# A change to a kernel

A Trainium2 kernel in raw Bass. Each change is traced through the code before it is run; then its result is given, and at the end why.

## The inputs

The reference program's inputs, by name, type and shape:

~~~text
x: float32 [8, 512, 512]
condB_theta: float32 [8]
condB_phi: float32 [8]
condB_t: float32 [8]
condB_safetyscore: float32 [8]
condB_gatescore: float32 [8]
L1_cond_W1: float32 [128, 512]
L1_cond_b1: float32 [512]
L1_cond_W2: float32 [512, 512]
L1_cond_b2: float32 [512]
L1_cond_Wsc: float32 [512, 512]
L1_cond_bsc: float32 [512]
L1_cond_Wsh: float32 [512, 512]
L1_cond_bsh: float32 [512]
L1_cond_gamma: float32 [512, 512]
L1_cond_beta: float32 [512, 512]
L1_cond_W_in: float32 [512, 512]
L1_cond_b_in: float32 [512]
L1_cond_W_out: float32 [512, 512]
L1_cond_b_out: float32 [512]
L2_cond_U: float32 [512, 32]
L2_cond_V: float32 [512, 32]
L2_cond_safety_bias: float32 [512]
L2_cond_gate_w1: float32 [128, 512]
L2_cond_gate_b1: float32 [128]
L2_cond_gate_w2: float32 [1, 128]
L2_cond_gate_b2: float32 [1]
L2_cond_resp_w: float32 [512, 32]
L2_cond_resp_b: float32 [512]
L3_cond_Wq: float32 [512, 512]
L3_cond_bq: float32 [512]
L3_cond_Wk: float32 [512, 512]
L3_cond_bk: float32 [512]
L3_cond_Wv: float32 [512, 512]
L3_cond_bv: float32 [512]
L3_cond_Wo: float32 [512, 512]
L3_cond_bo: float32 [512]
L3_cond_W1: float32 [512, 2048]
L3_cond_b1: float32 [2048]
L3_cond_W2: float32 [2048, 512]
L3_cond_b2: float32 [512]
L3_cond_gamma1: float32 [512]
L3_cond_beta1: float32 [512]
L3_cond_gamma2: float32 [512]
L3_cond_beta2: float32 [512]
~~~

## The kernel

This version passes the check below. Parts that the changes do not touch are left out, as marked.

~~~python
import itertools
from contextlib import ExitStack
import numpy as np
import concourse.bass as bass
import concourse.mybir as mybir
from concourse.alu_op_type import AluOpType as ALU
F32 = mybir.dt.float32
F32R = mybir.dt.float32r
ACT = mybir.ActivationFunctionType
P = 128
B, S, D = 8, 512, 512
J = D // P
T = S // P
H, DH = 16, 32
HG = P // DH
G = H // HG
R = 32
FF = 2048
M = FF // P
PAIRS = B // 2
LN_EPS = 1e-5
GS_EPS = 1e-8
MASKED = -1e30
INV_SQRT_DH = float(1.0 / np.sqrt(DH))
TWO_PI = 2.0 * np.pi
TWO_PI_1 = 6.28125
TWO_PI_2 = float(np.float32(np.round((TWO_PI - TWO_PI_1) * 2.0**21) / 2.0**21))
TWO_PI_3 = float(TWO_PI - TWO_PI_1 - TWO_PI_2)
ROUND = 12582912.0
SIN_MAX = 3.1415925
SMALLS = [
    ("t", B), ("theta", B), ("phi", B), ("safety", B), ("gate", B), ("freq", 1),
    ("quarter", 5 * B), ("half_pi", 5 * B), ("t_b1", J), ("t_b2", J), ("b_sc", J), ("b_sh", J),
    ("b_in", J), ("b_out", J), ("gate_b1", 1), ("gate_w2", 1), ("gate_b2", 1), ("safety_bias", J),
    ("resp_b", J), ("bq", G), ("bk", G), ("bv", G), ("bo", J), ("b1", M), ("b2", J),
    ("gamma1", J), ("beta1", J), ("gamma2", J), ("beta2", J),
]
SMALL_AT, _n = {}, 0
for _name, _width in SMALLS:
    SMALL_AT[_name] = (_n, _width)
    _n += _width
N_SMALLS = _n
CT, ST_, NST, CP, SP_, NSP, SCALE, SHIFT = 0, 1, 2, 3, 4, 5, 6, 6 + J
N_PA = 6 + 2 * J
STRENGTH, GATE, GATE_1, GB2 = 0, 1, 2, 3
N_PB = 3 + J
def small(smalls, name, col=None):
    at, width = SMALL_AT[name]
    return smalls[:, at:at + width] if col is None else smalls[:, at + col:at + col + 1]
def aligned(address):
    return -(-address // 32) * 32
def sample_at(ap, b):
    return ap[bass.ds(b, 1), :, :, :].rearrange("b p j t -> (b p) j t")
def three_pass(pe, out, hi_lo_pairs, start=True, stop=True):
    n = len(hi_lo_pairs)
    for k, (w_hi, w_lo, x_hi, x_lo) in enumerate(hi_lo_pairs):
        pe.matmul(out, w_hi, x_hi, start=start and k == 0, stop=False)
        pe.matmul(out, w_hi, x_lo, start=False, stop=False)
        last = pe.matmul(out, w_lo, x_hi, start=False, stop=stop and k == n - 1)
    return last
def wait_apart(eng, sem, value, waited):
    eng.wait_ge(sem, value)
    eng.sem_inc(waited, 1)
SEQ = [(0, 0)] + [block for b in range(B) for block in ([(0, b + 1)] if b + 1 < B else []) + [(1, b)]]
AT = {block: n for n, block in enumerate(SEQ)}
XSLOTS, ZSLOTS, HSLOTS, PSLOTS = 4, 3, 3, 6
QKV_HI, QKV_LO = (0, 2, 5), (1, 3, 4)
MEAN_OF = 1.0 / (S * D)
STATS = ([[(1, 0, 0), (1, 1, 3)], [(2, 0, 0), (2, 1, 3), (3, 0, 5), (3, 1, 7)]]
         + [[(n + 2, 0, (0, 4)[n % 2]), (n + 2, 1, (3, 7)[n % 2])] for n in range(2, 2 * B - 3)]
         + [[], [(2 * B - 1, 0, 0), (2 * B - 1, 1, 3)], []])
def modulation_phase(nc, io, keep, psum):
    smalls, ident, pa = keep["smalls"], keep["ident"], keep["pa"]
    with ExitStack() as ctx:
        def sb(name, shape, dt=F32):
            return ctx.enter_context(nc.sbuf_tensor("a_" + name, shape, dt))
        def sem(name):
            return nc.alloc_semaphore("a_" + name)
        flat = lambda a: a.rearrange("p j s -> p (j s)")
        x = [keep["samples"][:, 0, :, :], keep["samples"][:, 1, :, :], keep["tokens"][:], keep["result"][:]]
        z = [sb(f"z{n}", [P, J, S])[:] for n in range(ZSLOTS)]
        z2 = z[2]
        third = sb("hl", [P, 2 * J, S], F32R)
        hi, lo = ([a[:, J * part:J * (part + 1), :] for a in (keep["normed"], keep["stack"][0], third)] for part in range(2))
        angle, turns, sines = sb("angle", [P, 5 * B]), sb("turns", [P, 5 * B]), sb("sines", [P, 5 * B])
        wt1 = keep["raw"][:, 5, 2, :].rearrange("p (j k) -> p j k", j=J)
        junk = flat(keep["raw"][:, 5, 0:2, :]).bitcast(mybir.dt.bfloat16)
        wt2, wsc, wsh = (keep["raw"][:, n, :, :].rearrange("p j (a k) -> p j a k", a=J) for n in range(3))
        h1, h2, pick = sb("h1", [P, J, DH]), sb("h2", [P, J, DH]), sb("pick", [P, B])
        spread_out = [z2[:, n, :] for n in range(3)]
        raw_in, raw_out = keep["raw"][:, 3, :, :], keep["raw"][:, 4, :, :]
        w_hi = [keep["w_in_hi"], keep["w_out_hi"]]
        w_lo = [keep["w_in_lo"], keep["w_out_lo"]]
        whole = lambda w: w[:].rearrange("p j a k -> p (j a k)") if not isinstance(w, bass.AP) else w.rearrange("p j a k -> p (j a k)")
        to_nmean, to_var = (keep["raw"][:, 5, 3, n * P:(n + 1) * P] for n in range(2))
        sums, ssq = sb("sums", [P, 2 * B, J]), sb("ssq", [P, 2 * B])
        nmean, var, inv = sb("nmean", [P, 2 * B]), sb("var", [P, 2 * B]), sb("inv", [P, 2 * B])
        eps = sb("eps", [P, 1])
        gs_x, gs_gram, gs_inv = keep["gs_x"], keep["gs_gram"], keep["gs_inv"]
        gs_a, gs_t = keep["gs_state"][:, 0, :], keep["gs_state"][:, 1, :]
        gs_half, root, norm = sb("gs_half", [2 * R, 1]), sb("gs_root", [2 * R, 1]), sb("gs_norm", [2 * R, 1])
        row, square, excess, cut_a, cut_t = sb("gs_row", [2 * R, R]), *(sb("gs_" + n, [2 * R, 1]) for n in ("square", "excess", "cut_a", "cut_t"))
        small_ld, uv_ld = sem("small_ld"), sem("uv_ld")
        tw_ld = [sem(f"tw_ld{n}") for n in range(4)]
        win_ld, wout_ld, gamma_ld, beta_ld = sem("win_ld"), sem("wout_ld"), sem("gamma_ld"), sem("beta_ld")
        x_ld, stored = ([sem(f"{n}{s}") for s in range(XSLOTS)] for n in ("x_ld", "stored"))
        ident_made, consts_made = sem("ident_made"), sem("consts_made")
        angles, mlp_act = sem("angles"), sem("mlp_act")
        t_full, h2_set, pa_made = sem("t_full"), sem("h2_set"), sem("pa_made")
        out_act, out_dve = sem("out_act"), sem("out_dve")
        w_hi_set, w_lo_set = sem("w_hi_set"), sem("w_lo_set")
        cross, rotated = sem("cross"), sem("rotated")
        mean_full, nmean_set, squared, var_full, inv_set = (sem(n) for n in ("mean_full", "nmean_set", "squared", "var_full", "inv_set"))
        centred, shifted, silu, hi_set = sem("centred"), sem("shifted"), sem("silu"), sem("hi_set")
        lo_set, var_set = sem("lo_set"), sem("var_set")
        product, biased, result = sem("product"), sem("biased"), sem("result")
        gs_full, gs_set, gs_row, gs_root, gs_norms, gs_chain, gs_t_made = (
            sem("gs_" + n) for n in ("full", "set", "row", "root", "norms", "chain", "t_made"))
        bank = lambda u: psum[:, u % PSLOTS, :]
        stat_bank, gs_bank = psum[:, 6, :], psum[:, 7, :]
        t_bank = lambda k: psum[:, 2 + k, :]
        def freed(eng, u):
            st, b = SEQ[u // J]
            eng.wait_ge((biased, result)[st], J * b + u % J + 1)
        block = ctx.enter_context(nc.Block())
        @block.sync
        def _(sp):
            sp.dma_start(smalls[:], io["smalls"]).then_inc(small_ld, 16)
            sp.dma_start(gs_x[:], io["uv"]).then_inc(uv_ld, 16)
            sp.dma_start(wt1, io["t_w1"]).then_inc(tw_ld[0], 16)
            sp.dma_start(x[0], sample_at(io["x"], 0)).then_inc(x_ld[0], 16)
            sp.dma_start(wt2, io["t_w2"]).then_inc(tw_ld[1], 16)
            sp.dma_start(wsc, io["w_sc"]).then_inc(tw_ld[2], 16)
            sp.dma_start(wsh, io["w_sh"]).then_inc(tw_ld[3], 16)
            sp.dma_start(keep["gamma_t"][:], io["gamma_t"]).then_inc(gamma_ld, 16)
            sp.dma_start(keep["beta_t"][:], io["beta_t"]).then_inc(beta_ld, 16)
            sp.dma_start(raw_in, io["w_in"]).then_inc(win_ld, 16)
            sp.dma_start(x[1], sample_at(io["x"], 1)).then_inc(x_ld[1], 16)
            sp.dma_start(raw_out, io["w_out"]).then_inc(wout_ld, 16)
            for b in (2, 3):
                sp.dma_start(x[b], sample_at(io["x"], b)).then_inc(x_ld[b], 16)
            sp.wait_ge(t_full, 5)
            sp.wait_ge(w_lo_set, 2)
            for n, w in enumerate(("wq", "wk", "wv")):
                sp.dma_start(keep["raw"][:, QKV_LO[n], :, :], io[w]).then_inc(keep["w_ld"][n], 16)
            for b in range(B):
                s = b % XSLOTS
                sp.wait_ge(result, J * (b + 1))
                sp.dma_start(sample_at(io["x1"], b), x[s]).then_inc(stored[s], 16)
                if b + XSLOTS < B:
                    sp.wait_ge(stored[s], 16)
                    sp.dma_start(x[s], sample_at(io["x"], b + XSLOTS)).then_inc(x_ld[s], 16)
            for s in range(XSLOTS):
                sp.wait_ge(stored[s], 16 * (B // XSLOTS))
        @block.gpsimd
        def _(pool):
            pool.memset(to_nmean, -MEAN_OF).then_inc(consts_made, 1)
            pool.memset(to_var, MEAN_OF).then_inc(consts_made, 1)
            pool.memset(eps[:], LN_EPS / MEAN_OF / P).then_inc(consts_made, 1)
            pool.memset(h1[:], 0.0)
            pool.memset(h2[:], 0.0).then_inc(consts_made, 1)
            pool.memset(gs_half[:], 0.5).then_inc(gs_t_made, 1)
            def gs_length(i):
                pool.wait_ge(gs_row, i + 1)
                pool.tensor_tensor(root[:], row[:, i:i + 1], gs_half[:], ALU.pow).then_inc(gs_root, 1)
                pool.wait_ge(gs_root, i + 1)
                pool.tensor_scalar(norm[:], root[:], GS_EPS, None, ALU.add).then_inc(gs_norms, 1)
            def deviation(n):
                pool.wait_ge(var_set, n + 1)
                pool.tensor_tensor(inv[:, n:n + 1], var[:, n:n + 1], keep["minus_half"][:, 0:1], ALU.pow).then_inc(inv_set, 1)
            pool.memset(ident[:], 0.0).then_inc(ident_made, 1)
            pool.memset(keep["minus_half"][:], -0.5).then_inc(consts_made, 1)
            pool.wait_ge(consts_made, 5)
            pool.wait_ge(ident_made, 1)
            pool.affine_select(out=ident[:], in_=ident[:], compare_op=ALU.not_equal, fill=1.0, base=0,
                               pattern=[[-1, P]], channel_multiplier=1).then_inc(ident_made, 1)
            pool.wait_ge(ident_made, 2)
            pool.tensor_tensor(pick[:], ident[:, 0:B], ident[:, DH:DH + B], ALU.add).then_inc(ident_made, 1)
            for j in (2, 3):
                pool.wait_ge(ident_made, j + 1)
                pool.tensor_tensor(pick[:], pick[:], ident[:, j * DH:j * DH + B], ALU.add).then_inc(ident_made, 1)
            pool.wait_ge(ident_made, 5)
            pool.tensor_tensor(gs_t, ident[0:2 * R, 0:R], ident[0:2 * R, R:2 * R], ALU.add).then_inc(gs_t_made, 1)
            pool.wait_ge(gs_t_made, 2)
            left = iter(range(R))
            def gs_lengths(count=1):
                for i in itertools.islice(left, count):
                    gs_length(i)
            deviation(0)
            deviation(1)
            gs_lengths()
            for k in range(B + 1):
                first, second = AT.get((1, k)), AT.get((0, k + 2))
                if first is not None:
                    gs_lengths()
                    deviation(first)
                gs_lengths(3 if k else 1)
                if second is not None:
                    deviation(second)
                gs_lengths(1 if k else 0)
        @block.vector
        def _(dve):
            done, left = [0], iter(range(R))
            def chain(ins):
                done[0] += 1
                ins.then_inc(angles, 1)
                dve.wait_ge(angles, done[0])
            def gs_first():
                dve.wait_ge(gs_full, 1)
                dve.tensor_copy(gs_gram[:], gs_bank[0:2 * R, 0:R])
                dve.tensor_copy(gs_a, gs_bank[0:2 * R, 0:R]).then_inc(gs_set, 1)
                dve.wait_ge(gs_t_made, 2)
                gs_row_of(0)
            def gs_row_of(i):
                dve.wait_ge(gs_set, 2 * i + 1)
                dve.transpose(row[:], gs_a[:, i:i + 1].to_broadcast([2 * R, R])).then_inc(gs_row, 1)
            def gs_step():
                for i in itertools.islice(left, 1):
                    seen = 5 * i
                    dve.wait_ge(gs_norms, i + 1)
                    dve.reciprocal(gs_inv[:, i:i + 1], norm[:]).then_inc(gs_chain, 1)
                    if i + 1 < R:
                        dve.wait_ge(gs_chain, seen + 1)
                        dve.tensor_tensor(square[:], gs_inv[:, i:i + 1], gs_inv[:, i:i + 1], ALU.mult).then_inc(gs_chain, 1)
                        dve.wait_ge(gs_chain, seen + 2)
                        dve.tensor_scalar(excess[:], row[:, i:i + 1], square[:], 2.0, ALU.mult, ALU.subtract).then_inc(gs_chain, 1)
                        dve.tensor_scalar(cut_t[:], gs_t[:, i:i + 1], square[:], -1.0, ALU.mult, ALU.mult).then_inc(gs_chain, 1)
                        dve.wait_ge(gs_chain, seen + 3)
                        dve.tensor_scalar(cut_a[:], gs_a[:, i:i + 1], excess[:], square[:], ALU.mult, ALU.mult).then_inc(gs_chain, 1)
                        dve.wait_ge(gs_chain, seen + 5)
                        behind = slice(i + 1, R)
                        for part, cut in ((gs_a, cut_a), (gs_t, cut_t)):
                            dve.scalar_tensor_tensor(part[:, behind], row[:, behind], cut[:], part[:, behind], ALU.mult, ALU.add).then_inc(gs_set, 1)
                        gs_row_of(i + 1)
            def rotate(b, half):
                n, s = AT[0, b], b % XSLOTS
                c = (CT, CP)[half]
                dve.wait_ge(x_ld[s], 16 * (b // XSLOTS + 1))
                dve.wait_ge(cross, J * b + 2 * half + 2)
                xs = flat(x[s][:, 2 * half:2 * half + 2, :])
                dve.scalar_tensor_tensor(xs, xs, pa[:, b, c:c + 1], flat(z[n % ZSLOTS][:, 2 * half:2 * half + 2, :]),
                                         ALU.mult, ALU.add, accum_out=sums[:, n, half:half + 1]).then_inc(rotated, 1)
            def mean(n):
                width = (2, J)[SEQ[n][0]]
                dve.wait_ge(mean_full, n + 1)
                dve.tensor_reduce(nmean[:, n:n + 1], stat_bank[:, 0:width], mybir.AxisListType.X, ALU.add).then_inc(nmean_set, 1)
            def centre(n):
                st, b = SEQ[n]
                src = z[n % ZSLOTS] if st else x[b % XSLOTS]
                dve.wait_ge(nmean_set, n + 1)
                if st:
                    dve.wait_ge(squared, n + 1)
                else:
                    dve.wait_ge(rotated, 2 * b + 2)
                for half in range(2):
                    at = slice(2 * half, 2 * half + 2)
                    dve.scalar_tensor_tensor(flat(z[n % ZSLOTS][:, at, :]), flat(src[:, at, :]), nmean[:, n:n + 1],
                                             flat(keep["gamma_t"][:, at, :]), ALU.add, ALU.mult).then_inc(centred, 1)
            def spread(n):
                dve.wait_ge(var_full, n + 1)
                dve.tensor_copy(var[:, n:n + 1], stat_bank[:, J:J + 1]).then_inc(var_set, 1)
            def shift(n, *halves):
                dve.wait_ge(inv_set, n + 1)
                for half in halves or (0, 1):
                    zs = flat(z[n % ZSLOTS][:, 2 * half:2 * half + 2, :])
                    dve.wait_ge(centred, 2 * n + half + 1)
                    dve.scalar_tensor_tensor(zs, zs, inv[:, n:n + 1], flat(keep["beta_t"][:, 2 * half:2 * half + 2, :]),
                                             ALU.mult, ALU.add).then_inc(shifted, 1)
            def low(n, *halves):
                for half in halves or (0, 1):
                    at = slice(2 * half, 2 * half + 2)
                    dve.wait_ge(hi_set, J * n + 2 * half + 2)
                    dve.tensor_tensor(flat(lo[n % HSLOTS][:, at, :]), flat(z[n % ZSLOTS][:, at, :]),
                                      flat(hi[n % HSLOTS][:, at, :]).bitcast(F32), ALU.subtract).then_inc(lo_set, 1)
            def finish(b, jo):
                dve.wait_ge(product, J * AT[1, b] + jo + 1)
                xs = x[b % XSLOTS][:, jo, :]
                dve.scalar_tensor_tensor(xs, bank(J * AT[1, b] + jo), small(smalls, "b_out", jo), xs, ALU.add, ALU.add,
                                         accum_out=keep["pooled"][:, b, jo:jo + 1]).then_inc(result, 1)
            def weight_split(k, raw):
                dve.tensor_copy(whole(w_hi[k]), raw).then_inc(w_hi_set, 1)
                weight_low(k, whole(w_lo[k]), raw, whole(w_hi[k]))
            def weight_low(k, out, raw, high):
                dve.wait_ge(w_hi_set, k + 1)
                dve.tensor_tensor(out, raw, high.bitcast(F32), ALU.subtract).then_inc(w_lo_set, 1)
            dve.wait_ge(small_ld, 16)
            dve.tensor_scalar(angle[:, 0:B], small(smalls, "t"), 5000.0, small(smalls, "freq"), ALU.mult, ALU.mult)
            dve.tensor_copy(angle[:, B:2 * B], small(smalls, "theta"))
            dve.tensor_copy(angle[:, 2 * B:3 * B], small(smalls, "theta"))
            dve.tensor_copy(angle[:, 3 * B:4 * B], small(smalls, "phi"))
            chain(dve.tensor_copy(angle[:, 4 * B:5 * B], small(smalls, "phi")))
            chain(dve.scalar_tensor_tensor(turns[:], angle[:], 1.0 / TWO_PI, small(smalls, "quarter"), ALU.mult, ALU.add))
            chain(dve.tensor_scalar(turns[:], turns[:], ROUND, None, ALU.add))
            chain(dve.tensor_scalar(turns[:], turns[:], -ROUND, None, ALU.add))
            for step in (TWO_PI_1, TWO_PI_2, TWO_PI_3):
                chain(dve.scalar_tensor_tensor(angle[:], turns[:], -step, angle[:], ALU.mult, ALU.add))
            chain(dve.tensor_tensor(angle[:], angle[:], small(smalls, "half_pi"), ALU.add))
            chain(dve.tensor_scalar(angle[:], angle[:], SIN_MAX, -SIN_MAX, ALU.min, ALU.max))
            dve.wait_ge(mlp_act, 1)
            sine = lambda k: sines[:, k * B:(k + 1) * B]
            dve.tensor_copy(pa[:, :, ST_], sine(1))
            dve.tensor_scalar(pa[:, :, NST], sine(1), -1.0, None, ALU.mult)
            dve.tensor_copy(pa[:, :, CT], sine(2))
            dve.tensor_copy(pa[:, :, SP_], sine(3))
            dve.tensor_scalar(pa[:, :, NSP], sine(3), -1.0, None, ALU.mult)
            dve.tensor_copy(pa[:, :, CP], sine(4)).then_inc(angles, 1)
            dve.wait_ge(angles, 10)
            rotate(0, 0)
            dve.wait_ge(t_full, 3)
            dve.wait_ge(consts_made, 4)
            dve.tensor_tensor(h2[:, :, 0:B], t_bank(0)[:, 0:J * B].rearrange("p (j b) -> p j b", j=J),
                              small(smalls, "t_b2").unsqueeze(2).to_broadcast([P, J, B]), ALU.add).then_inc(h2_set, 1)
            rotate(0, 1)
            mean(0)
            dve.wait_ge(t_full, 4)
            dve.tensor_copy(spread_out[2], t_bank(3)).then_inc(out_dve, 1)
            dve.wait_ge(gamma_ld, 16)
            centre(0)
            spread(0)
            dve.wait_ge(t_full, 5)
            for k, col, b_name in ((0, SCALE, "b_sc"), (1, SHIFT, "b_sh")):
                dve.tensor_tensor(pa[:, :, col:col + J].rearrange("p b j -> p j b"),
                                  t_bank(k)[:, 0:J * B].rearrange("p (j b) -> p j b", j=J),
                                  small(smalls, b_name).unsqueeze(2).to_broadcast([P, J, B]), ALU.add).then_inc(pa_made, 1)
            dve.wait_ge(beta_ld, 16)
            shift(0)
            dve.wait_ge(win_ld, 16)
            weight_split(0, flat(raw_in))
            low(0)
            rotate(1, 0)
            rotate(1, 1)
            mean(1)
            centre(1)
            spread(1)
            shift(1)
            dve.wait_ge(wout_ld, 16)
            weight_split(1, flat(raw_out))
            low(1)
            gs_first()
            for k in range(B + 1):
                first, second = AT.get((1, k)), AT.get((0, k + 2))
                prev = AT.get((0, k + 1)) if k else None
                if prev is not None:
                    shift(prev, 0)
                if first is not None:
                    mean(first)
                if prev is not None:
                    shift(prev, 1)
                if first is not None:
                    gs_step()
                    centre(first)
                    spread(first)
                if k:
                    finish(k - 1, 0)
                else:
                    rotate(2, 0)
                    rotate(2, 1)
                gs_step()
                if prev is not None:
                    low(prev, 0)
                if first is not None:
                    shift(first, 0)
                if prev is not None:
                    low(prev, 1)
                if first is not None:
                    shift(first, 1)
                if k:
                    finish(k - 1, 1)
                    gs_step()
                if k == B - 1:
                    low(first)
                if k:
                    finish(k - 1, 2)
                if k and second is not None:
                    rotate(k + 2, 0)
                    rotate(k + 2, 1)
                if k:
                    finish(k - 1, 3)
                    gs_step()
                if first is not None and second is not None or k == B - 2:
                    low(first, 0)
                if second is not None:
                    mean(second)
                    centre(second)
                if first is not None and second is not None or k == B - 2:
                    low(first, 1)
                if second is not None:
                    spread(second)
                if k:
                    gs_step()
        @block.scalar
        def _(act):
            def crosses(b, half):
                n, s = AT[0, b], b % XSLOTS
                act.wait_ge(x_ld[s], 16 * (b // XSLOTS + 1))
                if n >= ZSLOTS:
                    act.wait_ge(lo_set, 2 * (n - ZSLOTS + 1))
                for j, c in ((0, ST_), (1, NST)) if half == 0 else ((2, SP_), (3, NSP)):
                    act.activation(z[n % ZSLOTS][:, j, :], x[s][:, j ^ 1, :], ACT.Copy, scale=pa[:, b, c:c + 1]).then_inc(cross, 1)
            def squares(n):
                st, b = SEQ[n]
                act.wait_ge(nmean_set, n + 1)
                if st == 0:
                    act.wait_ge(rotated, 2 * b + 2)
                else:
                    act.wait_ge(biased, J * (b + 1))
                act.activation(junk, flat(z[n % ZSLOTS] if st else x[b % XSLOTS]), ACT.Square, bias=nmean[:, n:n + 1],
                               accum_out=ssq[:, n:n + 1]).then_inc(squared, 1)
            def silu_high(n, j):
                b, zs = SEQ[n][1], z[n % ZSLOTS][:, j, :]
                act.wait_ge(shifted, 2 * n + j // 2 + 1)
                act.activation(zs, zs, ACT.Silu, bias=pa[:, b, SHIFT + j:SHIFT + j + 1],
                               scale=pa[:, b, SCALE + j:SCALE + j + 1]).then_inc(silu, 1)
                act.wait_ge(silu, J * n + j + 1)
                if j == 0 and n >= HSLOTS:
                    act.wait_ge(product, J * (n - HSLOTS + 1))
                act.activation(hi[n % HSLOTS][:, j, :], zs, ACT.Copy).then_inc(hi_set, 1)
            def bias(b, jo):
                n = AT[1, b]
                act.wait_ge(product, J * AT[0, b] + jo + 1)
                if jo == 0 and n >= ZSLOTS:
                    act.wait_ge(lo_set, 2 * (n - ZSLOTS + 1))
                act.activation(z[n % ZSLOTS][:, jo, :], bank(J * AT[0, b] + jo), ACT.Identity, bias=small(smalls, "b_in", jo),
                               accum_out=sums[:, n, jo:jo + 1]).then_inc(biased, 1)
            act.wait_ge(angles, 9)
            act.activation(sines[:], angle[:], ACT.Sin).then_inc(mlp_act, 1)
            act.wait_ge(t_full, 1)
            act.wait_ge(consts_made, 4)
            for j in range(J):
                ins = act.activation(h1[:, j, 0:B], t_bank(0)[:, j * B:(j + 1) * B], ACT.Silu, bias=small(smalls, "t_b1", j))
            ins.then_inc(mlp_act, 1)
            act.wait_ge(angles, 10)
            crosses(0, 0)
            act.wait_ge(t_full, 2)
            act.activation(spread_out[0], t_bank(1), ACT.Copy).then_inc(out_act, 1)
            crosses(0, 1)
            act.wait_ge(t_full, 4)
            act.activation(spread_out[1], t_bank(2), ACT.Copy).then_inc(out_act, 1)
            squares(0)
            act.wait_ge(pa_made, 2)
            for j in range(J):
                silu_high(0, j)
            crosses(1, 0)
            crosses(1, 1)
            squares(1)
            bias(0, 0)
            bias(0, 1)
            silu_high(1, 0)
            silu_high(1, 1)
            bias(0, 2)
            silu_high(1, 2)
            silu_high(1, 3)
            bias(0, 3)
            for k in range(B + 1):
                first, second = AT.get((1, k)), AT.get((0, k + 2))
                prev = AT.get((0, k + 1)) if k else None
                evac = k + 1 < B
                if first is not None:
                    squares(first)
                if prev is not None:
                    for j in range(J):
                        silu_high(prev, j)
                if second is not None:
                    crosses(k + 2, 0)
                    crosses(k + 2, 1)
                if first is not None:
                    silu_high(first, 0)
                    silu_high(first, 1)
                if evac:
                    bias(k + 1, 0)
                if first is not None:
                    silu_high(first, 2)
                    silu_high(first, 3)
                if evac:
                    bias(k + 1, 1)
                if second is not None:
                    squares(second)
                if evac:
                    bias(k + 1, 2)
                    bias(k + 1, 3)
        @block.tensor
        def _(pe):
            def mean(n):
                st, b = SEQ[n]
                if n:
                    pe.wait_ge(inv_set, n)
                if st:
                    pe.wait_ge(biased, J * (b + 1))
                else:
                    pe.wait_ge(rotated, 2 * b + 2)
                width = (2, J)[st]
                pe.matmul(stat_bank[:, 0:width], to_nmean, sums[:, n, 0:width], start=True, stop=True).then_inc(mean_full, 1)
            def variance(n):
                pe.wait_ge(squared, n + 1)
                pe.matmul(stat_bank[:, J:J + 1], to_var, ssq[:, n:n + 1], start=True, stop=False)
                pe.matmul(stat_bank[:, J:J + 1], to_var, eps[:], start=False, stop=True).then_inc(var_full, 1)
            def gs_products():
                pe.wait_ge(uv_ld, 16)
                for h in range(2):
                    for j in range(J):
                        last = pe.matmul(gs_bank[h * R:(h + 1) * R, 0:R], gs_x[:, h, :, j], gs_x[:, h, :, j], start=j == 0,
                                         stop=j == J - 1, tile_position=(0, h * R))
                last.then_inc(gs_full, 1)
            def half_tile(n, jo, half):
                st, u = SEQ[n][0], J * n + jo
                if half == 0 and u >= PSLOTS:
                    freed(pe, u - PSLOTS)
                for j in (2 * half, 2 * half + 1):
                    if jo == 0 and j % 2 == 0:
                        pe.wait_ge(lo_set, 2 * n + half + 1)
                    last = three_pass(pe, bank(u), [(w_hi[st][:, j, jo, :], w_lo[st][:, j, jo, :], hi[n % HSLOTS][:, j, :],
                                                     lo[n % HSLOTS][:, j, :])], start=j == 0, stop=j == J - 1)
                if half:
                    last.then_inc(product, 1)
            gs_products()
            pe.wait_ge(consts_made, 3)
            pe.wait_ge(tw_ld[0], 16)
            pe.wait_ge(mlp_act, 1)
            for j in range(J):
                last = pe.matmul(t_bank(0)[:, j * B:(j + 1) * B], wt1[:, j, :], sines[:, 0:B], start=True, stop=True)
            last.then_inc(t_full, 1)
            def in_rows(k, w, h):
                for j in range(J):
                    last = pe.matmul(t_bank(k)[j * DH:(j + 1) * DH, :], h[:, j, :], w[:, j, :, :].rearrange("p a k -> p (a k)"),
                                     start=True, stop=True, tile_position=(0, j * DH))
                return last
            def in_columns(k, rows):
                for jo in range(J):
                    last = pe.matmul(t_bank(k)[:, jo * B:(jo + 1) * B], rows[:, jo * P:(jo + 1) * P], pick[:], start=True, stop=True)
                return last
            pe.wait_ge(tw_ld[1], 16)
            pe.wait_ge(mlp_act, 2)
            in_rows(1, wt2, h1).then_inc(t_full, 1)
            pe.wait_ge(out_act, 1)
            pe.wait_ge(ident_made, 5)
            in_columns(0, spread_out[0]).then_inc(t_full, 1)
            mean(0)
            pe.wait_ge(h2_set, 1)
            pe.wait_ge(tw_ld[2], 16)
            in_rows(2, wsc, h2)
            pe.wait_ge(tw_ld[3], 16)
            in_rows(3, wsh, h2).then_inc(t_full, 1)
            pe.wait_ge(out_act, 2)
            in_columns(0, spread_out[1])
            pe.wait_ge(out_dve, 1)
            in_columns(1, spread_out[2]).then_inc(t_full, 1)
            variance(0)
            pe.wait_ge(w_lo_set, 1)
            for n in range(2 * B):
                st, b = SEQ[n]
                if n == AT[1, 0]:
                    pe.wait_ge(w_lo_set, 2)
                for at in range(2 * J):
                    half_tile(n, at // 2, at % 2)
                    for block_n, kind, when in STATS[n]:
                        if at == when:
                            (mean, variance)[kind](block_n)
GROUPS = G * B
SLOTS = range(-G - 1, GROUPS + G)
STEPS = 12
AFTER = B
U_TILES = ((T - 1,), (T - 2, 0), (1,))
UNITS = HG * len(U_TILES)
ROWS_AT = [P * t * (t + 1) // 2 for t in range(T)]
WIDTH = P * T * (T + 1) // 2
KEYS_AT = {0: 0, 1: S, 3: 2 * S - P, 2: 2 * S}
CTX_ORDER = (0, 1, 3, 2)
TURNS = [((0,), (0,)), ((0,), (1, 3)), ((1,), (0,)), ((1,), (1, 3)), ((0, 1), (2,)),
         ((2,), (0,)), ((2,), (1, 3)), ((3,), (0,)), ((3,), (1, 3)), ((2, 3), (2,))]
TURN_AT = (5, 6, 8, 9, 10, 11, 12, 14, 15, 16)
TURN_IN = {at % STEPS: k for k, at in enumerate(TURN_AT)}
TURNS_BY_DVE = {0: (0, 3, 6, 11), 1: (0, 3, 6, 11), 2: (0, 3, 5, 6, 9, 11), 3: (0, 3, 6, 11)}
V_LATER = (1, 3, 2)
def present(*samples):
    return all(0 <= b < B for b in samples)
def turn_at(n, u):
    k = TURN_IN.get(u)
    m = None if k is None else n - TURN_AT[k] // STEPS
    return (m, k) if k is not None and 0 <= m < GROUPS else None
def values_in(n):
    b, g = divmod(n, G)
    if g == 3 and present(b + 1):
        return b + 1, (0,) + (V_LATER if b + 1 == 0 else ())
    return b, (V_LATER if g == 0 and b and present(b) else ())
# ... lines 585 to 612 left out
def exps_until(n, u):
    return T * HG * n + T * (u // len(U_TILES)) + sum(len(t) for t in U_TILES[:u % len(U_TILES) + 1])
def attention_phase(nc, io, keep, psum):
    smalls, ident, pb, pooled = keep["smalls"], keep["ident"], keep["pb"], keep["pooled"]
    with ExitStack() as ctx:
        def sb(name, shape, dt=F32):
            return ctx.enter_context(nc.sbuf_tensor("b_" + name, shape, dt))
        def sem(name):
            return ctx.enter_context(nc.semaphore("b_" + name))
# ... lines 622 to 683 left out
        def wait_full(eng, name):
            eng.wait_ge(pj_full, PJ[name] + 1)
        def wait_taken(eng, name):
            who, count = PJ_TAKEN[PJ[name]]
            eng.wait_ge({"act": pj_act, "dve": pj_dve}[who], count)
        def wait_context(eng, n, j):
            eng.wait_ge(v_done, T * n + CTX_ORDER.index(j) + 1)
        def wait_stack(eng, n, heads):
            for h in heads:
                eng.wait_ge(stack_ld[h], 16 * 3 * (n + 1))
        def turn_out(eng, m, k, taken):
            heads, tiles = TURNS[k]
            if m:
                wait_context(eng, m - 1, tiles[-1])
            eng.wait_ge(t_full, len(TURNS) * m + k + 1)
            at, width = KEYS_AT[tiles[0]], S // len(heads)
            out = turned[:, heads[0]:heads[-1] + 1, at:at + width]
            return out, tn(m, k).rearrange("p (h q) -> p h q", h=len(heads))
        def dve_turns(n, u):
            return u in TURNS_BY_DVE[n % G]
# ... lines 704 to 714 left out
            def stack_rows(n):
                if n >= 2:
                    sp.wait_ge(s_full, UNITS * (n - 1))
                wait_taken(sp, ("k", *divmod(n, G)))
                for h in range(HG):
                    for row, (a, step) in enumerate(((1, 1), (0, 2), (1, 2))):
                        sp.dma_start(stack[n % 2][row * DH:(row + 1) * DH, 2 * h:2 * h + 2, :].bitcast(F32),
                                     qk[h * DH:(h + 1) * DH, a:a + step + 1:step, :]).then_inc(stack_ld[h], 16)
            def steered_out(b):
                wait_taken(sp, ("st", b, J - 1))
                sp.dma_start(sample_at(io["x2"], b), x[:]).then_inc(x2_st, 16)
            def sample_in(b):
                wait_full(sp, ("tin", b - 1, T - 1))
                sp.wait_ge(x2_st, 16 * b)
                sp.dma_start(x[:], sample_at(io["x1"], b)).then_inc(x_ld, 16)
            def attention_out(b, j):
                wait_taken(sp, ("wo", b, j))
                sp.dma_start(sample_at(io["d"], b)[:, j, :], d_out[:, j % 2, :]).then_inc(d_st[j % 2], 16)
            def first_after():
                wait_stack(sp, GROUPS - 1, range(HG))
                sp.dma_start(qk, sample_at(io["x2"], 0)).then_inc(sample_ld, 16)
                for k in range(2):
                    sp.wait_ge(d_st[k], 16 * 2)
                sp.wait_ge(xl_set, J * B)
                sp.dma_start(tok, sample_at(io["d"], 0)).then_inc(sample_ld, 16)
            def w_ahead(n):
                if n == 0:
                    wait_full(sp, ("k", B - 1, G - 1))
                src = io["w1"][:, n, :] if n < J else io["w2"][:, (n - J) * (M // J):(n - J + 1) * (M // J), :].rearrange("p m d -> p (m d)")
                sp.dma_start(keep["raw"][:, n, :, :].rearrange("p j d -> p (j d)"), src).then_inc(keep["w_ld"][n], 16)
# ... lines 745 to 777 left out
            def prepare_rstd(b):
                pool.wait_ge(mv_set, T * (b + 1))
                pool.tensor_scalar(var[:], mv[:, :, 1], LN_EPS, None, ALU.add).then_inc(var_set, 1)
                pool.wait_ge(var_set, b + 1)
                pool.tensor_tensor(rstd[:], var[:], keep["minus_half"][:], ALU.pow).then_inc(rstd_set, 1)
            def spread_recs(n):
                pool.wait_ge(rec_set, n + 1)
                if n:
                    wait_full(pool, ("bc", *divmod(n - 1, G)))
                pool.tensor_copy(rec_rows, recs[:].rearrange("p h t -> p t h").unsqueeze(3).to_broadcast([P, T, HG, DH])).then_inc(rec_spread, 1)
            def split(b, j):
                wait_taken(pool, ("tb", b, j))
                if b and j == 0:
                    wait_full(pool, ("k", b - 1, G - 1))
                    wait_full(pool, ("v", b - 1, V_LATER[-1]))
                pool.tensor_copy(by_tile(xh[:, j, :]), scaled(b, j)).then_inc(xh_set, 1)
                pool.wait_ge(xh_set, J * b + j + 1)
                pool.tensor_tensor(by_tile(xl[:, j, :]), scaled(b, j), by_tile(xh[:, j, :].bitcast(F32)), ALU.subtract).then_inc(xl_set, 1)
# ... lines 796 to 853 left out
            def result_constants():
                for j in range(J):
                    dve.tensor_scalar(pb[:, :, GB2 + j], small(smalls, "gate"), small(smalls, "b2", j), None, ALU.mult)
                dve.tensor_copy(pb[:, :, GATE], small(smalls, "gate"))
                dve.tensor_scalar(pb[:, :, GATE_1], small(smalls, "gate"), -1.0, None, ALU.add)
# ... lines 859 to 873 left out
            def qk_low(b, g, m):
                name = ("qk"[m], b, g)
                dve.wait_ge(qk_hi, 2 * (G * b + g) + m + 1)
                dve.scalar_tensor_tensor(qk[:, 3 * m, :].bitcast(F32R), pj(name), bias[m][:, g:g + 1], qk[:, 1 + m, :],
                                         ALU.add, ALU.subtract).then_inc(pj_dve, 1)
            def p_low(b):
                dve.wait_ge(p_hi, b + 1)
                dve.tensor_tensor(psb[R:2 * R, :], pj(("p", b, 0))[R:2 * R, :], psb[R:2 * R, :].bitcast(F32),
                                  ALU.subtract).then_inc(pj_dve, 1)
            def steered(b, j):
                wait_full(dve, ("st", b, j))
                dve.scalar_tensor_tensor(x[:, j, :], pj(("st", b, j)), pb[:, b, STRENGTH:STRENGTH + 1], x[:, j, :], ALU.mult,
                                         ALU.add).then_inc(pj_dve, 1)
            def statistics(b, t):
                wait_taken(dve, ("tin", b, t))
                dve.bn_stats(st[:, t, :], tokens_of(b)[:, t, :]).then_inc(stat_set, 1)
                dve.wait_ge(stat_set, T * b + t + 1)
                dve.bn_aggr(mv[:, t, :], st[:, t, :]).then_inc(mv_set, 1)
            def normalise(b, t):
                if t == 0:
                    dve.wait_ge(rstd_set, b + 1)
                dve.tensor_scalar(tokens_of(b)[:, t, :], tokens_of(b)[:, t, :], mv[:, t, 0:1], rstd[:, t:t + 1], ALU.subtract,
                                  ALU.mult).then_inc(normed, 1)
            def invert(n):
                dve.wait_ge(e_act, exps_until(n, UNITS - 1))
                if n:
                    dve.wait_ge(rec_spread, n)
                dve.reciprocal(recs[:], sums[n % 2][:]).then_inc(rec_set, 1)
            def over_sums(n):
                name = ("bc", *divmod(n, G))
                wait_full(dve, name)
                dve.wait_ge(ctx_out, n + 1)
                dve.tensor_tensor(ctx_at(n), ctx_at(n), pj(name), ALU.mult).then_inc(pj_dve, 1)
            def ctx_low(n):
                dve.wait_ge(ch_set, n + 1)
                dve.scalar_tensor_tensor(low_at(n), ctx_at(n), bias[2][:, n % G:n % G + 1], ch[:, n % G, :].bitcast(F32), ALU.add,
                                         ALU.subtract).then_inc(cl_set, 1)
            def turn_copy(m, k):
                out, got = turn_out(dve, m, k, t_dve)
                dve.tensor_copy(out, got).then_inc(t_dve, 1)
            def wo_low(j):
                dve.wait_ge(w_hi_set, j + 1)
                dve.tensor_tensor(w_lo["wo"][:, j, :], wo_raw[:, j, :], w_hi["wo"][:, j, :].bitcast(F32), ALU.subtract).then_inc(w_lo_set, 1)
            def w1_low(n):
                dve.wait_ge(w_hi_set, J + n + 1)
                dve.tensor_tensor(w1_lo[n], w1_raw[n], w1_hi[n].bitcast(F32), ALU.subtract).then_inc(w_lo_set, 1)
# ... lines 920 to 970 left out
            def weight_high(n):
                act.wait_ge(keep["w_ld"][n], 16)
                act.activation(qkv_hi[n], qkv_raw[n], ACT.Copy).then_inc(qkv_hi_set, 1)
# ... lines 974 to 993 left out
            def turn_copy(m, k):
                out, got = turn_out(act, m, k, t_act)
                act.activation(out, got, ACT.Copy).then_inc(t_act, 1)
            def qk_high(b, g, m):
                name, n = ("qk"[m], b, g), G * b + g
                if n and m == 0:
                    wait_stack(act, n - 1, range(HG))
                wait_full(act, name)
                act.activation(qk[:, 1 + m, :].bitcast(F32R), pj(name), ACT.Identity, bias=bias[m][:, g:g + 1]).then_inc(qk_hi, 1)
            def values_out(b, t):
                wait_full(act, ("v", b, t))
                if b and t:
                    wait_context(act, G * b - 1, t)
                if b > 1 and t == 0:
                    wait_context(act, G * (b - 1) - 1, t)
                act.activation(v_at(b, t), pj(("v", b, t)), ACT.Copy).then_inc(pj_act, 1)
# ... lines 1010 to 1018 left out
            def scale_back(b, j):
                gamma, beta = ("gamma1", "beta1") if b < AFTER else ("gamma2", "beta2")
                wait_full(act, ("tb", b, j))
                act.activation(scaled(b, j), by_tile(pj(("tb", b, j))), ACT.Identity, bias=small(smalls, beta, j),
                               scale=small(smalls, gamma, j)).then_inc(pj_act, 1)
            def p_high(b):
                wait_full(act, ("p", b, 0))
                act.activation(psb[0:3 * R, :], pj(("p", b, 0))[0:3 * R, :], ACT.Copy).then_inc(p_hi, 1)
            def context_out(n):
                wait_context(act, n, CTX_ORDER[-1])
                if n >= G + 1:
                    wait_full(act, ("wo", (n - G - 1) // G, J - 1))
                act.activation(ctx_at(n), ctx_bank, ACT.Copy).then_inc(ctx_out, 1)
            def ctx_high(n):
                wait_taken(act, ("bc", *divmod(n, G)))
                if n >= G:
                    wait_full(act, ("wo", n // G - 1, J - 1))
                act.activation(ch[:, n % G, :], ctx_at(n), ACT.Identity, bias=bias[2][:, n % G:n % G + 1]).then_inc(ch_set, 1)
            def attention_result(b, j):
                wait_full(act, ("wo", b, j))
                if 2 * b + j // 2:
                    act.wait_ge(d_st[j % 2], 16 * (2 * b + j // 2))
                act.activation(d_out[:, j % 2, :], pj(("wo", b, j)), ACT.Identity, bias=small(smalls, "bo", j)).then_inc(pj_act, 1)
            def wo_high(j):
                if j == 0:
                    act.wait_ge(wo_ld, 16)
                act.activation(w_hi["wo"][:, j, :], wo_raw[:, j, :], ACT.Copy).then_inc(w_hi_set, 1)
            def w1_high(n):
                act.wait_ge(keep["w_ld"][n], 32 if n < 3 else 16)
                act.wait_ge(s_full, UNITS * (GROUPS - 1 + n // 2))
                act.activation(w1_hi[n], w1_raw[n], ACT.Copy).then_inc(w_hi_set, 1)
# ... lines 1050 to 1108 left out
            def claim(name):
                k = PJ[name]
                if k >= 2:
                    who, count = PJ_TAKEN[k - 2]
                    pe.wait_ge({"act": pj_act, "dve": pj_dve}[who], count)
                return pj(name)
            def p_piece(b, j):
                name = ("p", b, 0)
                if j == 0:
                    pe.wait_ge(x_ld, 16 * (b + 1))
                    claim(name)
                last = pe.matmul(pj(name)[0:3 * R, :], uo[:, j, :, :].rearrange("p k r -> p (k r)"), x[:, j, :], start=j == 0, stop=j == J - 1)
                if j == J - 1:
                    last.then_inc(pj_full, 1)
            def steer_piece(b, j):
                if j == 0:
                    wait_taken(pe, ("p", b, 0))
                out = claim(("st", b, j))
                pe.matmul(out, steer[:, j, :], psb[:], start=True, stop=True).then_inc(pj_full, 1)
# ... lines 1128 to 1137 left out
            def tokens_back(b, j):
                if j == 0:
                    pe.wait_ge(normed, T * (b + 1))
                out = claim(("tb", b, j))
                for t in range(T):
                    last = pe.transpose(out[:, t * P:(t + 1) * P], tokens_of(b)[:, t, j * P:(j + 1) * P], ident[:])
                last.then_inc(pj_full, 1)
# ... lines 1145 to 1218 left out
            def recs_back(n):
                pe.wait_ge(rec_spread, n + 1)
                out = claim(("bc", *divmod(n, G)))
                for t in range(T):
                    last = pe.transpose(out[:, t * P:(t + 1) * P], rec_rows[:, t, :, :].rearrange("p h d -> p (h d)"), ident[:])
                last.then_inc(pj_full, 1)
# ... lines 1225 to 1310 left out
def feed_forward_phase(nc, io, keep, psum):
    smalls, ident, pb = keep["smalls"], keep["ident"], keep["pb"]
    MID_AT, TIN_AT, BACK_AT = 4, 5, 10
    with ExitStack() as ctx:
        def sb(name, shape, dt=F32):
            return ctx.enter_context(nc.sbuf_tensor("c_" + name, shape, dt))
        def sem(name):
            return ctx.enter_context(nc.semaphore("c_" + name))
# ... lines 1319 to 1358 left out
        def w2_tile(w, m, jo):
            at = m % (M // J) * D + jo * P
            return w[J + m // (M // J)][:, at:at + P]
# ... lines 1362 to 1370 left out
            def load(b):
                sp.dma_start(x, sample_at(io["x2"], b)).then_inc(x_ld, 16)
                sp.dma_start(d, sample_at(io["d"], b)).then_inc(d_ld, 16)
            def sample(b, ahead):
                if ahead:
                    wait_apart(sp, base_set, J * (b + 1), waited["sp"])
                    load(b + 1)
                wait_apart(sp, out_set, J * (b + 1), waited["sp"])
                sp.dma_start(sample_at(io["out"], b), base[:]).then_inc(out_st, 16)
# ... lines 1380 to 1387 left out
            def norm(b):
                wait_apart(pool, mv_set, T * (b + 1), waited["pool"])
                pool.tensor_scalar(var[:], mv[:, :, 1], LN_EPS, None, ALU.add).then_inc(var_set, 1)
                wait_apart(pool, var_set, b + 1, waited["pool"])
                pool.tensor_tensor(rstd[:], var[:], keep["minus_half"][:], ALU.pow).then_inc(rstd_set, 1)
            def sample(i, s, ahead):
                b = 2 * i + s
                if ahead:
                    norm(b + 1)
                for j in range(J):
                    wait_apart(pool, gated, J * b + J + j + 1, waited["pool"])
                    pool.tensor_scalar(base[:, j, :], base[:, j, :], cur[s][:, GB2 + j:GB2 + j + 1], None,
                                       ALU.add).then_inc(out_set, 1)
# ... lines 1401 to 1411 left out
            def weight_low(n):
                dve.wait_ge(w_hi_set, n - J + 1)
                dve.tensor_tensor(w_lo[n], w_raw[n], w_hi[n].bitcast(F32), ALU.subtract).then_inc(w_lo_set, 1)
# ... lines 1415 to 1417 left out
            def add_attention(b, j):
                if j == 0:
                    wait_apart(dve, x_ld, 16 * (b + 1), waited["dve"])
                    wait_apart(dve, d_ld, 16 * (b + 1), waited["dve"])
                dve.tensor_tensor(x[:, j, :], x[:, j, :], d[:, j, :], ALU.add).then_inc(mid_set, 1)
            def start_result(s, b, j):
                if j == 0:
                    wait_apart(dve, out_st, 16 * (b + 1), waited["dve"])
                    wait_apart(dve, cur_set, b + 1, waited["dve"])
                    wait_apart(dve, mid_set, J * (b + 1), waited["dve"])
                dve.scalar_tensor_tensor(base[:, j, :], d[:, j, :], cur[s][:, GATE_1:GATE_1 + 1], x[:, j, :], ALU.mult,
                                         ALU.add).then_inc(base_set, 1)
            def statistics(b, t):
                dve.wait_ge(tok_set, T * b + t + 1)
                dve.bn_stats(st[:, t, :], tok[:, t, :]).then_inc(stat_set, 1)
                wait_apart(dve, stat_set, T * b + t + 1, waited["dve"])
                dve.bn_aggr(mv[:, t, :], st[:, t, :]).then_inc(mv_set, 1)
            def normalise(b):
                dve.wait_ge(rstd_set, b + 1)
                for t in range(T):
                    dve.tensor_scalar(tok[:, t, :], tok[:, t, :], mv[:, t, 0:1], rstd[:, t:t + 1], ALU.subtract,
                                      ALU.mult).then_inc(normed, 1)
            def norm_low(s, b, j):
                dve.wait_ge(h_hi_set, J * b + j + 1)
                dve.tensor_tensor(by_tile(h_lo[s][:, j, :]), scaled(j), by_tile(h_hi[s][:, j, :].bitcast(F32)),
                                  ALU.subtract).then_inc(h_lo_set, 1)
            def split(b, m):
                n, k = M * b + m, m % 2
                wait_apart(dve, gelu_set, n + 3, waited["dve"])
                wait_apart(dve, added, n + 1, waited["dve"])
                dve.tensor_copy(act_hi[k][:], act_f[:]).then_inc(act_hi_set, 1)
                dve.wait_ge(act_hi_set, n + 3)
                dve.tensor_tensor(act_lo[k][:], act_f[:], act_hi[k][:].bitcast(F32), ALU.subtract).then_inc(act_lo_set, 1)
# ... lines 1451 to 1490 left out
            def weight_high(n):
                act.wait_ge(*raw_ld[n - J])
                act.activation(w_hi[n], w_raw[n], ACT.Copy).then_inc(w_hi_set, 1)
            act.sem_inc(gelu_set, 2)
            def tokens(b, t):
                act.wait_ge(tin_full, T * b + t + 1)
                act.activation(tok[:, t, :], turn(t), ACT.Copy).then_inc(tok_set, 1)
            def norm_high(s, b, j):
                act.wait_ge(tback_full, J * b + j + 1)
                act.activation(scaled(j), by_tile(turn(j)), ACT.Identity, bias=small(smalls, "beta2", j),
                               scale=small(smalls, "gamma2", j)).then_inc(h_set, 1)
                act.wait_ge(h_set, J * b + j + 1)
                act.activation(by_tile(h_hi[s][:, j, :]), scaled(j), ACT.Copy).then_inc(h_hi_set, 1)
            def gelu(b, m):
                n = M * b + m
                wait_apart(act, act_lo_set, n + 2, waited["act"])
                act.wait_ge(hidden_full, n + 1)
                act.activation(act_f[:], hidden(m), ACT.Gelu, bias=small(smalls, "b1", m)).then_inc(gelu_set, 1)
# ... lines 1509 to 1535 left out
            def tokens(b, t):
                if t == 0:
                    wait_apart(pe, mid_set, J * (b + 1), waited["pe"])
                if t >= 2:
                    wait_apart(pe, tok_set, T * b + t - 1, waited["pe"])
                for j in range(J):
                    last = pe.transpose(turn(t)[:, j * P:(j + 1) * P], x[:, j, t * P:(t + 1) * P], ident[:])
                last.then_inc(tin_full, 1)
            def back(b, j):
                if j == 0:
                    wait_apart(pe, normed, T * (b + 1), waited["pe"])
                if j >= 2:
                    wait_apart(pe, h_set, J * b + j - 1, waited["pe"])
                for t in range(T):
                    last = pe.transpose(turn(j)[:, t * P:(t + 1) * P], tok[:, t, j * P:(j + 1) * P], ident[:])
                last.then_inc(tback_full, 1)
            def first_product(s, b, m):
                n, at = M * b + m, slice(m * P, (m + 1) * P)
                if m == 0:
                    wait_apart(pe, h_lo_set, J * (b + 1), waited["pe"])
                wait_apart(pe, gelu_set, n + 1, waited["pe"])
                three_pass(pe, hidden(m), [(w_hi[j][:, at], w_lo[j][:, at], h_hi[s][:, j, :], h_lo[s][:, j, :])
                                           for j in range(J)]).then_inc(hidden_full, 1)
# ... lines 1559 to 1592 left out
    def rows_of(a):
        return a.reshape(P, J, *a.shape[1:])
    def cols_of(a):
        return np.moveaxis(a.reshape(*a.shape[:-1], P, J), -1, -2)
    def every(a):
        return np.broadcast_to(a.reshape(1, -1), (P, a.size))
# ... lines 1599 to 1632 left out
def build(nc, io):
    with ExitStack() as ctx:
        def sb(name, shape, dt=F32):
            return ctx.enter_context(nc.sbuf_tensor("k_" + name, shape, dt))
        psum = ctx.enter_context(nc.psum_tensor("psum", [P, 8, 512], F32))
# ... lines 1638 to 1640 left out
        keep = {
# ... lines 1642 to 1646 left out
            "d_st": [ctx.enter_context(nc.semaphore(f"d_st{n}")) for n in range(2)],
            "sample_ld": ctx.enter_context(nc.semaphore("sample_ld")),
            "w_ld": [ctx.enter_context(nc.semaphore(f"w_ld{n}")) for n in range(6)],
        }
        with ExitStack() as middle:
            for n, shape in (("pa", [P, B, N_PA]), ("pooled", [P, B, J]),
                             ("gs_x", [P, 2, R, J]), ("gs_state", [2 * R, 2, R]), ("gs_gram", [2 * R, R]), ("gs_inv", [2 * R, R])):
                keep[n] = middle.enter_context(nc.sbuf_tensor("k_" + n, shape, F32))
            with ExitStack() as first:
                for k, part in enumerate(("hi", "lo")):
                    keep[f"w_in_{part}"] = keep["stack"][1][:, J * k:J * (k + 1), :].rearrange("p j (a k) -> p j a k", a=J)
                    keep[f"w_out_{part}"] = first.enter_context(nc.sbuf_tensor(f"k_w_out_{part}", [P, J, J, P], F32R))
                for n in ("gamma_t", "beta_t"):
                    keep[n] = first.enter_context(nc.sbuf_tensor("k_" + n, [P, J, S], F32))
# ... lines 1661 to 1663 left out
def kernel(**inputs):
# ... lines 1665 to 1668 left out
    io = {n: nc.dram_tensor("in_" + n, a.shape, mybir.dt.from_np(a.dtype), kind="ExternalInput").ap()
          for n, a in arrays.items()}
    shape = (B, P, J, S)
    for n in ("x1", "x2", "d"):
        io[n] = nc.dram_tensor(n, shape, F32, kind="Internal").ap()
    io["out"] = nc.dram_tensor("out", shape, F32, kind="ExternalOutput").ap()
# ... lines 1675 to 1678 left out
~~~

## The check

Each version is built for the chip and then run in the instruction-level simulator with its race detector on. The run must end, and the outputs must be finite and agree with the reference within bounds. A version can fail by a data race, a semaphore race, a deadlock, NaN or inf, wrong values, a read of memory that it has not written, or a refusal by the build. The simulator fills memory that was never written with NaN and refuses most reads of bytes that still belong to an earlier tile.

## Change 1, to the kernel above

~~~diff
--- before.py
+++ after.py
@@ -194,7 +194,7 @@
                 if first is not None:
                     gs_lengths()
                     deviation(first)
-                gs_lengths(3 if k else 1)
+                gs_lengths(4 if k else 1)
                 if second is not None:
                     deviation(second)
                 gs_lengths(1 if k else 0)
@@ -358,6 +358,7 @@
                 gs_step()
                 if prev is not None:
                     low(prev, 0)
+                    gs_step()
                 if first is not None:
                     shift(first, 0)
                 if prev is not None:
~~~

### Trace

1. Hunk one, Pool `k` loop: `gs_lengths(3 if k else 1)` becomes `gs_lengths(4 if k else 1)`. It touches `root`, `norm`, reads of `row`, and semaphores `gs_row`, `gs_root`, `gs_norms`. Hunk two, DVE `k` loop: a `gs_step()` goes after `low(prev, 0)`, under `prev is not None`. It touches `gs_inv`, `square`, `excess`, `cut_a`, `cut_t`, `gs_state`, `row`, reads of `norm`, and semaphores `gs_norms`, `gs_chain`, `gs_set`, `gs_row`.

2. Supply on each engine. Both draw from `iter(range(R))`, R = 32, through `islice`, so an exhausted iterator emits nothing. `prev` exists for k = 1..6, `first` for 0..7, `second` for 0..5. DVE emits 2 steps at k = 0, then 1+1+1+1+1+1 = 6 per trip: k = 1 takes 2..7, k = 2 takes 8..13, k = 3 takes 14..19, k = 4 takes 20..25, k = 5 takes 26..31. Pool emits L0 before the loop, L1 and L2 at k = 0, then 6 per trip: k = 1 takes L3..L8, k = 4 takes L21..L26, k = 5 takes L27..L31. Both reach 32 exactly.

3. Does k = 0 to 1 lock up? Block numbers: AT(1,0) = 2, AT(0,2) = 3, AT(1,1) = 4, AT(0,3) = 5. At k = 0, DVE step 0 needs L0, then makes row 1; `spread(2)` follows; step 1 needs L1 and makes row 2; `shift(2)` needs `inv_set` 3. Pool runs L1, `deviation(2)`, L2, `deviation(3)`. L2 needs only row 2, which is made before `spread(3)`. No cycle.

4. Trip k = 1. Pool: L3, dev(4), L4, L5, L6, L7, dev(5), L8. DVE: `shift(3,0)`, `mean(4)`, `shift(3,1)`, step 2 (makes row 3), `centre(4)`, `spread(4)`, `finish(0,0)`, step 3 (needs L3, makes row 4), `low(3,0)`, new step 4. Step 4 waits `gs_norms` 5, so L4, which stands behind dev(4). That waits `pool.wait_ge(var_set, n + 1)`, value 5, signalled by `spread(4)` already issued earlier. The new wait closes.

5. Could dev(5), now behind one more length, be wanted before L7 can run? L7 needs `gs_row` 8, from the end of step 6. Step 5 follows `finish(0,1)`, step 6 follows `finish(0,3)`, then come `mean(5)`, `centre(5)`, `spread(5)`, step 7. Step 7 needs L7, ahead of dev(5), with row 7 present. The first DVE user of dev(5) is `shift(5,0)` at k = 2, after all of these. L8 needs row 8 from step 7, and step 8 at k = 2 uses it. Had only Pool grown, dev(7) would sit behind L13 and row 13, which step 12 would make only at k = 3, after `shift(7,0)` waits for dev(7); the DVE hunk makes that row at k = 2.

6. PE also consumes `inv_set`: `mean(n)` waits value n. `mean(5)` needs dev(4), behind only L3; `mean(6)` needs dev(5), behind L7 whose row comes from step 6, ahead of DVE's `mean(6)`. `finish` and `low` depend on PE and ACT, which wait on no gs length themselves: one reaches them only through these deviations or through earlier DVE instructions. No loop arises.

7. Middle trip k = 4: Pool L21, dev(10), L22..L25, dev(11), L26. DVE steps 20, 21, `low`, 22, 23, 24, 25. Row 21 comes from step 20; row 25 from step 24, before `spread(11)` and step 25. Same alignment.

8. Last: k = 5, Pool L27, dev(12), L28..L31, dev(13), nothing more. DVE step 26 uses L26, then 27, 28, 29, 30, 31; step 31 only writes `gs_inv` because `i + 1 < R` is false. At k = 6 to 8 both are empty, and the deviations stand alone, each behind its own `spread`.

9. Do single buffers race at the new place? `norm` for i+1 is written after `gs_row` i+2, signalled behind `gs_chain` waits that cover the reciprocal of step i. `row` is rewritten after `gs_norms` i+1, covering Pool's read, and after `gs_set` 2i+3; the count is 1 + 2(i+1), so both updates have finished reading `row`. `gs_chain` gains five per step: reciprocal, square, excess, cut_t, cut_a, agreeing with `seen = 5 * i`.

10. Neighbours `low(prev, 0)` and `shift(first, 0)` touch `z`, `hi`, `lo`, `beta_t`, `inv`, none shared with gs buffers. Each keeps its own `hi_set`, `inv_set`, `centred` waits; no wait was removed. The inserted operands are those of existing steps, in SBUF from partition 0, so no new operand form arises. Arithmetic order of the 32 steps is unchanged, hence values too.

11. The semaphores keep one producer each: DVE for `gs_row`, `gs_set`, `gs_chain`; Pool for `gs_norms`, `gs_root`. Final totals are unchanged. Later readers of `gs_inv` are left out, and it is complete earlier than before.

12. The riskiest new access is step 4's read of `norm` behind L4 and dev(4); `spread(4)` before it, together with `dve.wait_ge(gs_norms, i + 1)`, closes it. No fault was found, and the forecast is that the version passes.

Verdict before the run: it passes the check (chance of passing: 96 in 100).

### Result

The version passed the check.

## Why change 1 passed

A near version deadlocked:

~~~text
DeadlockException: Deadlock detected!
simulate(): machine quiescent with 35 timeline(s) still parked — deadlock:
  core 0 I-1396: parked on SemWait { wait: SyncWait { sync_type: semaphore, id: 141, ant_name: Some("a_nmean_set"), wait_mode: sem_ge_imm, wait_value: Some(8), wait_reg: None }, receive_overhead_ns: 4 }
  core 0 I-187: parked on SemWait { wait: SyncWait { sync_type: semaphore, id: 150, ant_name: Some("a_var_set"), wait_mode: sem_ge_imm, wait_value: Some(8), wait_reg: None }, receive_overhead_ns: 35 }
[cut]
~~~

From that version to this one:

~~~diff
--- before.py
+++ after.py
@@ -195,5 +195,5 @@
                     gs_lengths()
                     deviation(first)
-                gs_lengths(3 if k else 1)
+                gs_lengths(4 if k else 1)
                 if second is not None:
                     deviation(second)
~~~

The danger is order on two queues that wait for each other. On DVE, trip k ≥ 1 runs five steps (from k = 1 to 5) before `spread(second)`. Pool must produce the length for the fifth of them before it parks in `deviation(second)` on `pool.wait_ge(var_set, n + 1)`. With `gs_lengths(4 if k else 1)` it does: each trip from k = 1 to 4 of the passing version is six lengths against six steps, and k = 5 has the last five lengths, L27 to L31, against steps 26 to 31, since L26 was already made at k = 4. At k = 2 Pool runs L9, deviation(6), L10 to L13, deviation(7), while DVE's steps before `mean(7)` are 8 to 12.

The near version kept the added `gs_step()` but had `gs_lengths(3 if k else 1)`, so five lengths met six steps. Trip k = 1 still worked: its fifth step, 6, needs L6, which precedes deviation(5). At k = 2 Pool runs L8, deviation(6), L9 to L11, deviation(7), L12. Step 12 waits for `gs_norms` 13, from L12. L12 stands behind deviation(7), which waits for `a_var_set` 8 from `spread(7)`, and that stands behind step 12. The message shows I-187 parked on `a_var_set` 8. I-1396 waits for `a_nmean_set` 8, which `mean(7)` would supply; it is likely `squares(7)`, a bystander. The rule, that a wait holds everything behind it on its queue, comes from the code and the message.

On a chip. No chip run of this version is shown, and a pass in the simulator leaves that open.

The trace in hindsight. Step 5 decided it: it put L7 ahead of deviation(5) and matched it with step 6, and step 7 repeated this for k = 4. Step 2's totals, six per trip (on Pool only five are left at k = 5) and 32 on each side, hold on recount. Step 12 named step 4's read of `norm` as the riskiest access, but the near run parks at deviation(7), at k = 2, the same relation that step 5 had closed for deviation(5) at k = 1. The result settles that this ordering closes in the simulator. Step 11 left the later readers of `gs_inv` open; the pass shows no fault there in simulation.

To carry over. When a step is added to a loop on one engine that a second engine feeds through its own queue, count both per trip and check that the length for each step before a cross-engine wait's producer is issued ahead of that wait, over several trips, since a deficit of one may close on the first and deadlock on the second.
